# A change to a kernel

A Trainium2 kernel in raw Bass. Each change is traced through the code before it is run; then its result is given, and at the end why.

## The inputs

The reference program's inputs, by name, type and shape:

~~~text
x: float32 [32, 128, 128]
ctx_768: float32 [32, 77, 96]
mask_BxS2_bk0: bool [32, 77]
L0_xattn_Wq: float32 [128, 512]
L0_xattn_Wk: float32 [96, 512]
L0_xattn_Wv: float32 [96, 512]
L0_xattn_Wo: float32 [512, 128]
L0_xattn_bo: float32 [128]
L0_ffn_wg: float32 [128, 8]
L0_ffn_w1: float32 [8, 128, 512]
L0_ffn_b1: float32 [8, 512]
L0_ffn_w2: float32 [8, 512, 128]
L0_ffn_b2: float32 [8, 128]
L1_xattn_Wq: float32 [128, 1024]
L1_xattn_Wk: float32 [96, 1024]
L1_xattn_Wv: float32 [96, 1024]
L1_xattn_Wo: float32 [1024, 128]
L1_xattn_bo: float32 [128]
L1_ffn_router_w: float32 [128, 8]
L1_ffn_w_in: float32 [8, 128, 128]
L1_ffn_b_in: float32 [8, 128]
L1_ffn_w_out: float32 [8, 128, 128]
L1_ffn_b_out: float32 [8, 128]
L2_xattn_Wq: float32 [128, 128]
L2_xattn_bq: float32 [128]
L2_xattn_Wk: float32 [96, 128]
L2_xattn_bk: float32 [128]
L2_xattn_Wv: float32 [96, 128]
L2_xattn_bv: float32 [128]
L2_ffn_router_w: float32 [128, 8]
L2_ffn_router_b: float32 [8]
L2_ffn_w1: float32 [8, 128, 1024]
L2_ffn_w2: float32 [8, 512, 128]
L3_xattn_ln_x_g: float32 [96]
L3_xattn_ln_x_b: float32 [96]
L3_xattn_ln_l_g: float32 [128]
L3_xattn_ln_l_b: float32 [128]
L3_xattn_qn_g: float32 [64]
L3_xattn_kn_g: float32 [64]
L3_xattn_Wq: float32 [128, 128]
L3_xattn_Wkv: float32 [256, 96]
L3_xattn_Wlkv: float32 [256, 128]
L3_xattn_Wo: float32 [128, 128]
L3_xattn_bo: float32 [128]
L3_ffn_w_gate: int32 [384, 128]
L3_ffn_w_up: int32 [384, 128]
L3_ffn_w_down: int32 [128, 384]
~~~

## The kernel

This version passes the check below. Parts that the changes do not touch are left out, as marked.

~~~python
from contextlib import ExitStack
import concourse.bass as bass
from concourse import mybir
F32 = mybir.dt.float32
I32 = mybir.dt.int32
U8 = mybir.dt.uint8
ALU = mybir.AluOpType
ACT = mybir.ActivationFunctionType
AX = mybir.AxisListType
ds = bass.ds
P = 128
NB = 32
D = 128
S2 = 77
DC = 96
HD = 64
NE = 8
G = 4
NG = NB // G
CAP = 2 * NB * P // NE
EPS = 1e-5
RMS_EPS = 1e-8
FLT_MAX = 3.4028234663852886e38
BANK = 512
ENGINES = 4
LAST = 9
def at_least(eng, sem, value):
    if isinstance(value, int) and value <= 0:
        return
    eng.wait_ge(sem, value)
def within(n, low, high):
    return not isinstance(n, int) or low <= n < high
def steps(eng, step, total, head, tail):
    for n in range(head):
        step(n, n % 2)
    with eng.Fori(head // 2, (total - tail) // 2) as i:
        for u in (0, 1):
            step(i * 2 + u, u)
    for n in range(total - tail, total):
        step(n, n % 2)
class Stage:
    def __init__(self, sem):
        self.bn = sem("bn")
        self.mv = sem("mv")
        self.ve = sem("ve")
        self.rstd = sem("rstd")
        self.xn = sem("xn")
        self.bn2 = sem("bn2")
        self.mv2 = sem("mv2")
        self.ve2 = sem("ve2")
        self.rstd2 = sem("rstd2")
        self.xn2 = sem("xn2")
        self.xt_ps = sem("xt_ps")
        self.xt_sb = sem("xt_sb")
        self.xall = sem("xall")
# ... lines 56 to 58 left out
        self.q_ps = sem("q_ps")
        self.q_sb = sem("q_sb")
        self.k_ps = sem("k_ps")
        self.k_sb = sem("k_sb")
        self.v_ps = sem("v_ps")
        self.v_sb = sem("v_sb")
        self.t_ps = sem("t_ps")
        self.t_sb = sem("t_sb")
        self.qkv_ps = sem("qkv_ps")
        self.sq = sem("sq")
        self.ss = sem("ss")
        self.sr = sem("sr")
        self.sr2 = sem("sr2")
        self.qk = sem("qk")
        self.qkt_ps = sem("qkt_ps")
        self.qt_sb = sem("qt_sb")
# ... lines 75 to 83 left out
        self.ex = sem("ex")
# ... lines 85 to 87 left out
        self.pt_ps = sem("pt_ps")
        self.pt_sb = sem("pt_sb")
# ... lines 90 to 92 left out
        self.l_ps = sem("l_ps")
        self.lg = sem("lg")
        self.gate_step = sem("gate_step")
        self.cnt_ps = sem("cnt_ps")
        self.gb = sem("gb")
        self.gt_ps = sem("gt_ps")
        self.gt_sb = sem("gt_sb")
        self.bb_ps = sem("bb_ps")
        self.bb = sem("bb")
        self.w0 = sem("w0")
        self.w1 = sem("w1")
        self.up_ps = sem("up_ps")
        self.act = sem("act")
        self.h = sem("h")
        self.y_ps = sem("y_ps")
        self.added = sem("added")
        self.x = sem("x")
class Loads:
# ... lines 111 to 117 left out
        self.ffn2 = sem("ffn2")
        self.ffn3 = sem("ffn3")
        self.l3 = sem("l3")
        self.ctxn = sem("ctxn")
        self.out = sem("out")
class Constants:
    def __init__(self, sem):
        self.zero = sem("zero")
        self.order = sem("order")
        self.ready = sem("ready")
        self.bias = sem("bias")
def build(nc, t, out):
    with ExitStack() as ctx:
        def sb(name, shape, dt=F32):
            return ctx.enter_context(nc.sbuf_tensor("sb_" + name, shape, dt))
        X = sb("X", [P, NB, D])
        ctxT = sb("ctxT", [DC, NB * S2])
        ident = sb("ident", [P, P])
        raw = sb("raw", [P, 10752])
        work = sb("work", [P, 5600])
        score = sb("score", [P, 2, 16 * S2])
        foldT = sb("foldT", [DC, 16 * P])
        foldV = sb("foldV", [DC, 16 * D])
        ctx_b = sb("ctx_b", [DC, 2, G * S2])
        xn = sb("xn", [P, G, D])
        xnT = sb("xnT", [P, 2, G * P])
# ... lines 144 to 153 left out
        xall = sb("xall", [P, NB * P])
        hid = sb("hid", [P, 2, 4, BANK])
        w1 = sb("w1", [P, 2, 1024])
        w2 = sb("w2", [P, 2, 4, D])
        b1 = sb("b1", [P, 2, 4])
        silu = sb("silu", [P, 2, BANK])
# ... lines 160 to 163 left out
        wr = sb("wr", [P, 3, NE])
        rb = sb("rb", [P, NE])
        lg = sb("lg", [P, NB, NE])
        ga = sb("ga", [P, NB, NE])
        gc = sb("gc", [P, NB, NE])
        pick = sb("pick", [P, NE, 2, NB])
        pref = sb("pref", [P, NE * 2 * NB])
        first = sb("first", [P, NE * 2 * NB])
        gtop = sb("gtop", [P, 2, NB])
        gtmp = sb("gtmp", [P, NB])
        order = sb("order", [P, NE])
        upper = sb("upper", [P, P])
        ones = sb("ones", [P, P])
# ... lines 177 to 181 left out
        sq = sb("sq", [P, 512])
        ss = sb("ss", [P, 8])
        sr = sb("sr", [P, 8])
        sr2 = sb("sr2", [P, 8])
        mask8 = sb("mask8", [P, NB * S2], U8)
        bank = [ctx.enter_context(nc.psum_tensor(f"bank{i}", [P, BANK], F32)) for i in range(8)]
        def sems(kind, prefix):
            return kind(lambda n: ctx.enter_context(nc.semaphore(f"{prefix}_{n}")))
        stage = [sems(Stage, "even"), sems(Stage, "odd")]
        passed = ctx.enter_context(nc.semaphore("passed"))
        phase_done = ctx.enter_context(nc.semaphore("phase_done"))
        loads = sems(Loads, "load")
        const = sems(Constants, "const")
        def phase_start(eng, k):
            if k > 0:
                eng.wait_ge(phase_done, ENGINES * k)
        def clear_last_phase(pool, k):
            if k > 0:
                old = stage[(k - 1) % 2]
                pool.sem_clear(range(old.bn.num, old.x.num + 1))
        def phase_end(eng):
            eng.drain().then_inc(phase_done, 1)
        def tile(n):
            return X[:, ds(n, 1), :].rearrange("p a d -> p (a d)")
        def hold(dve, sem, value):
            dve.wait_ge(sem, value)
            dve.sem_inc(passed, 1)
        def ln_stats(dve, s, n, u, g):
            for i in range(g):
                dve.bn_stats(bnst[:, u, i, :], tile(n * g + i)).then_inc(s.bn, 1)
            hold(dve, s.bn, (n + 1) * g)
            for i in range(g):
                dve.bn_aggr(mv[:, u, i, :], bnst[:, u, i, :]).then_inc(s.mv, 1)
        def ln_rstd(pool, s, n, u, g):
            pool.wait_ge(s.mv, (n + 1) * g)
            pool.tensor_tensor(ve[:, u, 0:g], mv[:, u, 0:g, 1], epss[:, 0:g], ALU.add).then_inc(s.ve, 1)
            pool.wait_ge(s.ve, n + 1)
            pool.tensor_tensor(rstd[:, u, 0:g], ve[:, u, 0:g], mhalf[:, 0:g], ALU.pow).then_inc(s.rstd, 1)
# ... lines 220 to 242 left out
        RING = (4, 5, 6)
# ... lines 244 to 356 left out
            def step(n, u):
                if within(n, 0, NB - 1):
                    ln_rstd(pool, s, n + 1, 1 - u, 1)
                    fetch(n + 1, 1 - u)
# ... lines 361 to 495 left out
            def step(n, u):
                if within(n, 0, NG - 1):
                    ln_rstd(pool, s, n + 1, 1 - u, G)
                    fetch(n + 1, 1 - u)
# ... lines 500 to 636 left out
        KL = S2 + P
# ... lines 638 to 847 left out
        class Ffn:
            def __init__(self, layer, phase, experts, chunks, func, gated, ranks, router, biased):
                self.layer, self.phase, self.experts, self.chunks = layer, phase, experts, chunks
                self.func, self.gated, self.ranks, self.router, self.biased = func, gated, ranks, router, biased
                self.slots = {(4, False): 4, (1, False): 2, (4, True): 2, (3, True): 3}[chunks, gated]
                self.load = (loads.ffn0, loads.ffn1, loads.ffn2, loads.ffn3)[layer]
                self.s = stage[phase % 2]
        def chunk_at(f, g, c):
            return (g * f.chunks + c) % f.slots
        def up_bank(f, slot, half=0):
            return bank[2 * slot + half] if f.gated else bank[slot]
        def over_experts(eng, f, body):
            if f.experts == 1:
                body(0, 0, 0)
# ... lines 862 to 880 left out
        def ffn_pe(pe, f):
# ... lines 882 to 884 left out
            def front(n, u):
                pe.wait_ge(s.xn, n + 1)
                at_least(pe, s.xt_sb, n)
                for i in range(G):
                    ins = pe.transpose(bank[0][:, i * P:(i + 1) * P], xn[:, i, :], ident[:, :])
                ins.then_inc(s.xt_ps, 1)
                if f.ranks:
                    pe.wait_ge(s.xt_sb, n + 1)
                    at_least(pe, s.lg, n - 1)
                    for i in range(G):
                        ins = pe.matmul(bank[1 + u][:, i * NE:(i + 1) * NE], xnT[:, u, i * P:(i + 1) * P],
                                        wr[:, f.layer, :], start=True, stop=True)
                    ins.then_inc(s.l_ps, 1)
            steps(pe, front, NG, 2, 2)
            if f.layer == 0:
                pe.wait_ge(s.gate_step, 16)
                pe.wait_ge(const.ready, 3)
                rhs = pick[:, :, :, :].rearrange("p e k b -> p (e k b)")
                pe.matmul(bank[3][:, :], upper[:, :], rhs, start=True, stop=True)
                pe.matmul(bank[4][:, :], ones[:, :], rhs, start=True, stop=True).then_inc(s.cnt_ps, 1)
            if f.biased:
                def bias(n, u):
                    pe.wait_ge(s.gb, n + 1)
                    at_least(pe, s.gt_sb, n)
                    for i in range(G):
                        ins = pe.transpose(bank[5][0:NE, i * P:(i + 1) * P], gb[:, i * NE:(i + 1) * NE], ident[:, :])
                    ins.then_inc(s.gt_ps, 1)
                    pe.wait_ge(s.gt_sb, n + 1)
                    at_least(pe, s.bb, n)
                    for i in range(G):
# ... lines 915 to 997 left out
            def front(n, u):
                if within(n, 0, NG - 1):
                    ln_rstd(pool, s, n + 1, 1 - u, G)
                pool.wait_ge(s.xt_sb, n + 1)
                pool.tensor_copy(xall[:, ds(n * G * P, G * P)], xnT[:, u, :]).then_inc(s.xall, 1)
            steps(pool, front, NG, 2, 2)
            phase_end(pool)
        def softmax_and_choice(dve, f):
            s = f.s
            done = [0]
            def link(ins):
                done[0] += 1
                ins.then_inc(s.gate_step, 1)
                dve.wait_ge(s.gate_step, done[0])
            def per_expert(ap):
                return ap.unsqueeze(2).to_broadcast([P, NB, NE])
            src = lg[:, :, :]
            dve.wait_ge(s.lg, NG)
            link(dve.reduce_max(gtmp[:, :], src, AX.X))
            link(dve.tensor_tensor(gc[:, :, :], src, per_expert(gtmp[:, :]), ALU.subtract))
            dve.wait_ge(s.ex, 1)
            link(dve.reduce_sum(gtmp[:, :], ga[:, :, :], AX.X))
            link(dve.reciprocal(gtmp[:, :], gtmp[:, :]))
# ... lines 1021 to 1029 left out
                if r + 1 < f.ranks:
                    link(dve.scalar_tensor_tensor(out=ga[:, :, :], in0=chosen, scalar=-2.0, in1=ga[:, :, :],
                                                  op0=ALU.mult, op1=ALU.add))
            if f.layer == 0:
                assert done[0] == 16
                flat = pick[:, :, :, :].rearrange("p e k b -> p (e k b)")
                link(dve.tensor_tensor(gtmp[:, :], gtop[:, 0, :], gtop[:, 1, :], ALU.add))
                link(dve.reciprocal(gtmp[:, :], gtmp[:, :]))
                link(dve.tensor_tensor(gtop[:, :, :], gtop[:, :, :],
                                       gtmp[:, :].unsqueeze(1).to_broadcast([P, 2, NB]), ALU.mult))
                dve.wait_ge(s.cnt_ps, 1)
                link(dve.tensor_tensor_scan(pref[:, :], first[:, :], bank[4][:, :], 0.0, ALU.mult, ALU.add))
                link(dve.tensor_tensor(pref[:, :], pref[:, :], bank[4][:, :], ALU.subtract))
                link(dve.tensor_tensor(pref[:, :], pref[:, :], bank[3][:, :], ALU.add))
                link(dve.tensor_scalar(pref[:, :], pref[:, :], float(CAP), None, ALU.is_le))
                link(dve.tensor_tensor(flat, flat, pref[:, :], ALU.mult))
            out_view = gates[:, :, :]
            for r in range(f.ranks):
                link(dve.tensor_tensor(pick[:, :, r, :], pick[:, :, r, :],
# ... lines 1049 to 1052 left out
            else:
                link(dve.tensor_copy(out_view, pick[:, :, 0, :].rearrange("p e b -> p b e")))
        gate_of = gates[:, :, :].rearrange("p b e -> p (b e)")
        def ffn_dve(dve, f):
            s, C, R = f.s, f.chunks, f.slots
            phase_start(dve, f.phase)
            dve.wait_ge(f.load, 16 * 2)
            ln_stats(dve, s, 0, 0, G)
            ln_apply(dve, s, 0, 0, G, s.xt_ps)
# ... lines 1062 to 1121 left out
        attn = [Attention(0, 0, 8), Attention(1, 2, 16)]
        ffn = [Ffn(0, 1, NE, 4, ACT.Relu, False, 2, True, True),
               Ffn(1, 3, NE, 1, ACT.Gelu_apprx_tanh, False, 2, True, True),
               Ffn(2, 5, NE, 4, ACT.Silu, True, 1, True, False),
               Ffn(3, 8, 1, 3, ACT.Silu, True, 0, False, False)]
# ... lines 1127 to 1129 left out
        def row(ap, e):
            return ap[ds(e, 1)].rearrange("a p n -> (a p) n")
        def expert_w2(ap, e):
            return ap[ds(e, 1)].rearrange("a p c d -> (a p) c d")
# ... lines 1134 to 1159 left out
        def _(sp):
            sp.dma_start(X[:, :, :], t["x"].rearrange("b s d -> s b d")).then_inc(loads.x, 16)
            sp.dma_start(ctxT[:, :], t["ctxT"]).then_inc(loads.x, 16)
            for a in attn:
                q = f"L{a.layer}_"
                sp.dma_start(a.wqT, t[q + "wqT"]).then_inc(a.load, 16)
                sp.dma_start(a.wkT, t[q + "wkT"]).then_inc(a.load, 16)
                sp.dma_start(a.wvT, t[q + "wvT"]).then_inc(a.load, 16)
                sp.dma_start(a.woh, t[q + "wo"]).then_inc(a.load, 16)
                if a.layer == 0:
                    small()
            LAST > 1 and ffn_sp(sp, ffn[0], lambda e: row(t["L0_w1"], e), lambda e: expert_w2(t["L0_w2"], e),
                   lambda e: row(t["L0_b1"], e))
            LAST > 3 and ffn_sp(sp, ffn[1], lambda e: row(t["L1_w1"], e), lambda e: expert_w2(t["L1_w2"], e),
                   lambda e: row(t["L1_b1"], e))
            phase_start(sp, min(LAST, ffn[2].phase))
            sp.dma_start(ctxn, t["ctx"].rearrange("b s c -> s b c")).then_inc(loads.ctxn, 16)
            sp.dma_start(mask8[:, :], t["mask"].partition_broadcast(P)).then_inc(loads.ctxn, 16)
            sp.dma_start(lay3.w1i, t["L3_w1"]).then_inc(loads.ffn3, 16)
            sp.dma_start(lay3.w2i, t["L3_w2"]).then_inc(loads.ffn3, 16)
            LAST > 5 and ffn_sp(sp, ffn[2], lambda e: row(t["L2_w1"], e), lambda e: expert_w2(t["L2_w2"], e),
                   lambda e: row(t["L0_b1"], e))
            phase_start(sp, LAST)
            sp.dma_start(out.rearrange("b s d -> s b d"), X[:, :, :]).then_inc(loads.out, 16)
            sp.wait_ge(loads.out, 16)
        @block.gpsimd
        def _(pool):
            pool.memset(mhalf[:, :], -0.5).then_inc(const.zero, 1)
            pool.memset(ones[:, :], 1.0).then_inc(const.zero, 1)
            pool.memset(epss[:, :], EPS).then_inc(const.zero, 1)
            pool.memset(first[:, :], 1.0).then_inc(const.zero, 1)
            pool.memset(ident[:, :], 0.0).then_inc(const.zero, 1)
            pool.wait_ge(const.zero, 5)
            pool.affine_select(out=ident[:, :], in_=ident[:, :], compare_op=ALU.not_equal, fill=1.0, base=0,
                               pattern=[[-1, P]], channel_multiplier=1).then_inc(const.ready, 1)
            pool.affine_select(out=upper[:, :], in_=ones[:, :], compare_op=ALU.is_ge, fill=0.0, base=0,
                               pattern=[[1, P]], channel_multiplier=-1).then_inc(const.ready, 1)
            pool.memset(first[:, :].rearrange("p (e n) -> p e n", e=NE)[:, :, 0:1], 0.0).then_inc(const.ready, 1)
            for e in range(NE):
                pool.memset(order[:, e:e + 1], float(NE - e)).then_inc(const.order, 1)
            LAST > 0 and attn_pool(pool, attn[0])
            LAST > 1 and ffn_pool(pool, ffn[0])
            LAST > 2 and attn_pool(pool, attn[1])
            LAST > 3 and ffn_pool(pool, ffn[1])
            LAST > 4 and attn2_pool(pool)
            LAST > 5 and ffn_pool(pool, ffn[2])
            LAST > 6 and ctx3_pool(pool)
            LAST > 7 and attn3_pool(pool)
            LAST > 8 and ffn_pool(pool, ffn[3])
        @block.scalar
        def _(act):
            LAST > 0 and attn_act(act, attn[0])
            LAST > 1 and ffn_act(act, ffn[0])
            LAST > 2 and attn_act(act, attn[1])
            LAST > 3 and ffn_act(act, ffn[1])
            LAST > 4 and attn2_act(act)
            LAST > 5 and ffn_act(act, ffn[2])
            LAST > 6 and ctx3_act(act)
            LAST > 7 and attn3_act(act)
            LAST > 8 and ffn_act(act, ffn[3])
        @block.vector
        def _(dve):
            dve.wait_ge(const.bias, 16 * 4)
            dve.wait_ge(const.ready, 3)
            dve.wait_ge(const.order, NE)
            LAST > 0 and attn_dve(dve, attn[0])
            LAST > 1 and ffn_dve(dve, ffn[0])
            LAST > 2 and attn_dve(dve, attn[1])
            LAST > 3 and ffn_dve(dve, ffn[1])
            LAST > 4 and attn2_dve(dve)
            LAST > 5 and ffn_dve(dve, ffn[2])
            LAST > 6 and ctx3_dve(dve)
            LAST > 7 and attn3_dve(dve)
            LAST > 8 and ffn_dve(dve, ffn[3])
        @block.tensor
        def _(pe):
            LAST > 0 and attn_pe(pe, attn[0])
            LAST > 1 and ffn_pe(pe, ffn[0])
            LAST > 2 and attn_pe(pe, attn[1])
            LAST > 3 and ffn_pe(pe, ffn[1])
            LAST > 4 and attn2_pe(pe)
            LAST > 5 and ffn_pe(pe, ffn[2])
            LAST > 6 and ctx3_pe(pe)
            LAST > 7 and attn3_pe(pe)
            LAST > 8 and ffn_pe(pe, ffn[3])
_OUT = (NB, P, D)
def kernel(**inputs):
    import numpy as np
# ... lines 1248 to 1256 left out
    arrays = {
# ... lines 1258 to 1271 left out
        "L3_qn_g": np.tile(a["L3_xattn_qn_g"], 2).reshape(D, 1),
        "L3_kn_g": np.tile(a["L3_xattn_kn_g"], 2).reshape(D, 1),
# ... lines 1274 to 1284 left out
    t = {k: nc.dram_tensor("in_" + k, v.shape, mybir.dt.from_np(v.dtype), kind="ExternalInput").ap()
         for k, v in arrays.items()}
    out = nc.dram_tensor("out_dram", _OUT, F32, kind="ExternalOutput").ap()
# ... lines 1288 to 1290 left out
~~~

## The check

Each version is built for the chip and then run in the instruction-level simulator with its race detector on. The run must end, and the outputs must be finite and agree with the reference within bounds. A version can fail by a data race, a semaphore race, a deadlock, NaN or inf, wrong values, a read of memory that it has not written, or a refusal by the build. The simulator fills memory that was never written with NaN and refuses most reads of bytes that still belong to an earlier tile.

## Change 1, to the kernel above

~~~diff
--- before.py
+++ after.py
@@ -4,6 +4,7 @@
 F32 = mybir.dt.float32
 I32 = mybir.dt.int32
 U8 = mybir.dt.uint8
+U32 = mybir.dt.uint32
 ALU = mybir.AluOpType
 ACT = mybir.ActivationFunctionType
 AX = mybir.AxisListType
@@ -18,26 +19,27 @@
 G = 4
 NG = NB // G
 CAP = 2 * NB * P // NE
+NT = NB + NE - 1
+SPARE = NE * CAP
 EPS = 1e-5
 RMS_EPS = 1e-8
 FLT_MAX = 3.4028234663852886e38
 BANK = 512
 ENGINES = 4
-LAST = 9
 def at_least(eng, sem, value):
     if isinstance(value, int) and value <= 0:
         return
     eng.wait_ge(sem, value)
 def within(n, low, high):
     return not isinstance(n, int) or low <= n < high
-def steps(eng, step, total, head, tail):
+def steps(eng, step, total, head, tail, by=2):
     for n in range(head):
-        step(n, n % 2)
-    with eng.Fori(head // 2, (total - tail) // 2) as i:
-        for u in (0, 1):
-            step(i * 2 + u, u)
+        step(n, n % by)
+    with eng.Fori(head // by, (total - tail) // by) as i:
+        for u in range(by):
+            step(i * by + u, u)
     for n in range(total - tail, total):
-        step(n, n % 2)
+        step(n, n % by)
 class Stage:
     def __init__(self, sem):
         self.bn = sem("bn")
@@ -45,11 +47,6 @@
         self.ve = sem("ve")
         self.rstd = sem("rstd")
         self.xn = sem("xn")
-        self.bn2 = sem("bn2")
-        self.mv2 = sem("mv2")
-        self.ve2 = sem("ve2")
-        self.rstd2 = sem("rstd2")
-        self.xn2 = sem("xn2")
         self.xt_ps = sem("xt_ps")
         self.xt_sb = sem("xt_sb")
         self.xall = sem("xall")
@@ -104,6 +101,15 @@
         self.up_ps = sem("up_ps")
         self.act = sem("act")
         self.h = sem("h")
+        self.zeroed = self.t_ps
+        self.counts = self.t_sb
+        self.in0, self.in1 = self.q_sb, self.k_ps
+        self.in_ps, self.in_sb = self.k_sb, self.v_ps
+        self.ht_ps, self.ht_sb = self.v_sb, self.pt_ps
+        self.y_sb = self.pt_sb
+        self.out0, self.out1 = self.sq, self.ss
+        self.first_added = self.qt_sb
+        self.bn2, self.mv2, self.ve2, self.rstd2, self.xn2 = self.l_ps, self.lg, self.gt_ps, self.gt_sb, self.bb_ps
         self.y_ps = sem("y_ps")
         self.added = sem("added")
         self.x = sem("x")
@@ -120,12 +126,16 @@
         self.l3 = sem("l3")
         self.ctxn = sem("ctxn")
         self.out = sem("out")
+        self.scattered = sem("scattered")
+        self.gathered = [sem(f"gathered{q}") for q in range(4)]
 class Constants:
     def __init__(self, sem):
         self.zero = sem("zero")
         self.order = sem("order")
         self.ready = sem("ready")
         self.bias = sem("bias")
+        self.cleared = sem("cleared")
+        self.slots = sem("slots")
 def build(nc, t, out):
     with ExitStack() as ctx:
         def sb(name, shape, dt=F32):
@@ -136,8 +146,9 @@
         raw = sb("raw", [P, 10752])
         work = sb("work", [P, 5600])
         score = sb("score", [P, 2, 16 * S2])
-        foldT = sb("foldT", [DC, 16 * P])
-        foldV = sb("foldV", [DC, 16 * D])
+        fold = sb("fold", [P, 16 * P + 16 * D])
+        foldT = fold[0:DC, 0:16 * P]
+        foldV = fold[0:DC, 16 * P:]
         ctx_b = sb("ctx_b", [DC, 2, G * S2])
         xn = sb("xn", [P, G, D])
         xnT = sb("xnT", [P, 2, G * P])
@@ -201,6 +212,8 @@
                 pool.sem_clear(range(old.bn.num, old.x.num + 1))
         def phase_end(eng):
             eng.drain().then_inc(phase_done, 1)
+        slots_x = nc.dram_tensor("slots_x", (SPARE + 2 * NB * P, D), F32, kind="Internal").ap()
+        slots_y = nc.dram_tensor("slots_y", (SPARE, D), F32, kind="Internal").ap()
         def tile(n):
             return X[:, ds(n, 1), :].rearrange("p a d -> p (a d)")
         def hold(dve, sem, value):
@@ -852,6 +865,9 @@
                 self.slots = {(4, False): 4, (1, False): 2, (4, True): 2, (3, True): 3}[chunks, gated]
                 self.load = (loads.ffn0, loads.ffn1, loads.ffn2, loads.ffn3)[layer]
                 self.s = stage[phase % 2]
+                self.sorted = layer in (0, 2)
+                self.scatters = {0: 2 * NB, 2: 3 * NB}.get(layer)
+                self.loads = {0: 3, 1: 2, 2: 4, 3: 2}[layer]
         def chunk_at(f, g, c):
             return (g * f.chunks + c) % f.slots
         def up_bank(f, slot, half=0):
@@ -896,12 +912,6 @@
                                         wr[:, f.layer, :], start=True, stop=True)
                     ins.then_inc(s.l_ps, 1)
             steps(pe, front, NG, 2, 2)
-            if f.layer == 0:
-                pe.wait_ge(s.gate_step, 16)
-                pe.wait_ge(const.ready, 3)
-                rhs = pick[:, :, :, :].rearrange("p e k b -> p (e k b)")
-                pe.matmul(bank[3][:, :], upper[:, :], rhs, start=True, stop=True)
-                pe.matmul(bank[4][:, :], ones[:, :], rhs, start=True, stop=True).then_inc(s.cnt_ps, 1)
             if f.biased:
                 def bias(n, u):
                     pe.wait_ge(s.gb, n + 1)
@@ -1011,6 +1021,8 @@
                 dve.wait_ge(s.gate_step, done[0])
             def per_expert(ap):
                 return ap.unsqueeze(2).to_broadcast([P, NB, NE])
+            if f.layer == 2:
+                dve.memset(pick[:, :, 1, :], 0.0).then_inc(s.zeroed, 1)
             src = lg[:, :, :]
             dve.wait_ge(s.lg, NG)
             link(dve.reduce_max(gtmp[:, :], src, AX.X))
@@ -1030,19 +1042,9 @@
                 if r + 1 < f.ranks:
                     link(dve.scalar_tensor_tensor(out=ga[:, :, :], in0=chosen, scalar=-2.0, in1=ga[:, :, :],
                                                   op0=ALU.mult, op1=ALU.add))
-            if f.layer == 0:
-                assert done[0] == 16
-                flat = pick[:, :, :, :].rearrange("p e k b -> p (e k b)")
-                link(dve.tensor_tensor(gtmp[:, :], gtop[:, 0, :], gtop[:, 1, :], ALU.add))
-                link(dve.reciprocal(gtmp[:, :], gtmp[:, :]))
-                link(dve.tensor_tensor(gtop[:, :, :], gtop[:, :, :],
-                                       gtmp[:, :].unsqueeze(1).to_broadcast([P, 2, NB]), ALU.mult))
-                dve.wait_ge(s.cnt_ps, 1)
-                link(dve.tensor_tensor_scan(pref[:, :], first[:, :], bank[4][:, :], 0.0, ALU.mult, ALU.add))
-                link(dve.tensor_tensor(pref[:, :], pref[:, :], bank[4][:, :], ALU.subtract))
-                link(dve.tensor_tensor(pref[:, :], pref[:, :], bank[3][:, :], ALU.add))
-                link(dve.tensor_scalar(pref[:, :], pref[:, :], float(CAP), None, ALU.is_le))
-                link(dve.tensor_tensor(flat, flat, pref[:, :], ALU.mult))
+            if f.sorted:
+                assert done[0] == CHOSEN[f.ranks]
+                return link, done
             out_view = gates[:, :, :]
             for r in range(f.ranks):
                 link(dve.tensor_tensor(pick[:, :, r, :], pick[:, :, r, :],
@@ -1053,6 +1055,394 @@
             else:
                 link(dve.tensor_copy(out_view, pick[:, :, 0, :].rearrange("p e b -> p b e")))
         gate_of = gates[:, :, :].rearrange("p b e -> p (b e)")
+        CHOSEN = {1: 10, 2: 16}
+        sort_ = work[:, 4928:5600]
+        tile_start = sort_[:, 0:NT]
+        spare = sort_[:, 40:40 + 2 * NB]
+        cap_start = sort_[:, 104:104 + NE]
+        tiles_of = sort_[:, 112:112 + NE]
+        base = sort_[:, 120:120 + NE]
+        slot_f = sort_[:, 128:192]
+        keep = sort_[:, 192:256]
+        slot_out = sort_[:, 256:320].bitcast(U32)
+        slot_in = sort_[:, 320:384].bitcast(U32)
+        expert_f = sort_[:, 384:384 + NT]
+        expert_of = sort_[:, 424:424 + NT].bitcast(I32)
+        iota_i = sort_[:, 464:464 + 112].bitcast(I32)
+        slot_g = sort_[:, 576:640]
+        flat = pick[:, :, :, :].rearrange("p e k b -> p (e k b)")
+        w1all = raw[:, 0:NE * 1024]
+        b2all = work[:, 0:NE * D]
+        xin = score[:, :, 0:BANK]
+        yout = silu
+        second = hid[:, :, :, :].rearrange("p a b c -> p (a b c)")
+        tokens = xall[:, :].rearrange("p (b d) -> p b d", d=D)
+        def sorted_front_pe(pe, f):
+            s = f.s
+            phase_start(pe, f.phase)
+            pe.wait_ge(f.load, 16 * f.loads)
+            def front(n, u):
+                pe.wait_ge(s.xn, n + 1)
+                at_least(pe, s.xt_sb, n)
+                for i in range(G):
+                    ins = pe.transpose(bank[0][:, i * P:(i + 1) * P], xn[:, i, :], ident[:, :])
+                ins.then_inc(s.xt_ps, 1)
+                pe.wait_ge(s.xt_sb, n + 1)
+                at_least(pe, s.lg, n - 1)
+                for i in range(G):
+                    ins = pe.matmul(bank[1 + u][:, i * NE:(i + 1) * NE], xnT[:, u, i * P:(i + 1) * P],
+                                    wr[:, f.layer, :], start=True, stop=True)
+                ins.then_inc(s.l_ps, 1)
+            steps(pe, front, NG, 2, 2)
+            pe.wait_ge(s.gate_step, CHOSEN[f.ranks])
+            if f.ranks == 1:
+                pe.wait_ge(s.zeroed, 1)
+            pe.wait_ge(const.ready, 3)
+            pe.matmul(bank[3][:, :], upper[:, :], flat, start=True, stop=True)
+            pe.matmul(bank[4][:, :], ones[:, :], flat, start=True, stop=True).then_inc(s.cnt_ps, 1)
+        def sorted_front_act(act, f):
+            s = f.s
+            phase_start(act, f.phase)
+            def front(n, u):
+                act.wait_ge(s.xt_ps, n + 1)
+                at_least(act, s.l_ps, n - 1)
+                nc.scalar.copy(xnT[:, u, :], bank[0][:, :]).then_inc(s.xt_sb, 1)
+            steps(act, front, NG, 2, 2)
+            act.wait_ge(s.gate_step, 2)
+            nc.scalar.activation(ga[:, :, :], gc[:, :, :], ACT.Exp).then_inc(s.ex, 1)
+        def sorted_front_pool(pool, f):
+            s = f.s
+            phase_start(pool, f.phase)
+            clear_last_phase(pool, f.phase)
+            ln_rstd(pool, s, 0, 0, G)
+            def front(n, u):
+                if within(n, 0, NG - 1):
+                    ln_rstd(pool, s, n + 1, 1 - u, G)
+                pool.wait_ge(s.xn, n + 1)
+                pool.tensor_copy(tokens[:, ds(n * G, G), :], xn[:, :, :]).then_inc(s.xall, 1)
+            steps(pool, front, NG, 2, 2)
+            pool.iota(iota_i[:, 0:NT], [[P, NT]], base=0, channel_multiplier=0).then_inc(s.counts, 1)
+            if f.layer == 0:
+                pool.iota(iota_i[:, 40:104], [[P, 2 * NB]], base=SPARE, channel_multiplier=1).then_inc(s.counts, 1)
+                pool.iota(iota_i[:, 104:112], [[CAP, NE]], base=0, channel_multiplier=0).then_inc(s.counts, 1)
+            pool.wait_ge(s.gate_step, SLOTTED[f.layer])
+            pool.wait_ge(s.xall, NG)
+            pool.wait_ge(const.slots, 16 * (SPARE // (NB * P)))
+            for k in range(f.ranks):
+                for b in range(NB):
+                    c = k * NB + b
+                    pool.indirect_dma_start(slots_x, bass.IndirectOffsetOnAxis(ap=slot_in[:, c:c + 1], axis=0),
+                                            tokens[:, b, :], None).then_inc(loads.scattered, 16)
+        def sorted_back_pool(pool, f, out0, out1):
+            s = f.s
+            pool.wait_ge(loads.scattered, 16 * f.scatters)
+            pool.wait_ge(s.out0, 16 * out0)
+            pool.wait_ge(s.out1, 16 * out1)
+            for b in range(NB):
+                for k in range(f.ranks):
+                    dst = (tokens[:, b, :], second[:, b * D:(b + 1) * D])[k]
+                    c = k * NB + b
+                    pool.indirect_dma_start(dst, None, slots_y,
+                                            bass.IndirectOffsetOnAxis(ap=slot_out[:, c:c + 1], axis=0))\
+                        .then_inc(loads.gathered[b // 8], 16)
+            phase_end(pool)
+        def sorted_front_dve(dve, f):
+            s = f.s
+            phase_start(dve, f.phase)
+            dve.wait_ge(f.load, 16 * f.loads)
+            def normalise(n, u):
+                ln_stats(dve, s, n, u, G)
+                at_least(dve, s.xall, n)
+                ln_apply(dve, s, n, u, G, s.xt_ps)
+            normalise(0, 0)
+            def front(n, u):
+                if within(n, 0, NG - 1):
+                    normalise(n + 1, 1 - u)
+                dve.wait_ge(s.l_ps, n + 1)
+                dst = lg[:, ds(n * G, G), :]
+                src = bank[1 + u][:, 0:G * NE].rearrange("p (g e) -> p g e", g=G)
+                if f.layer == 2:
+                    dve.tensor_tensor(dst, src, rb[:, :].unsqueeze(1).to_broadcast([P, G, NE]), ALU.add)\
+                       .then_inc(s.lg, 1)
+                else:
+                    dve.tensor_copy(dst, src).then_inc(s.lg, 1)
+            steps(dve, front, NG, 2, 2)
+            link, done = softmax_and_choice(dve, f)
+            per_e = pref[:, :].rearrange("p (e n) -> p e n", e=NE)
+            def places():
+                dve.wait_ge(s.cnt_ps, 1)
+                link(dve.tensor_tensor_scan(pref[:, :], first[:, :], bank[4][:, :], 0.0, ALU.mult, ALU.add))
+                if f.layer == 2:
+                    dve.wait_ge(s.counts, 1)
+                    link(dve.tensor_copy(tile_start, iota_i[:, 0:NT]))
+                    cmp = lg[:, :, :].rearrange("p b e -> p (b e)")
+                    link(dve.tensor_copy(slot_g[:, 0:NE], per_e[:, :, 2 * NB - 1]))
+                    c3 = compare.rearrange("p (e t) -> p e t", e=NE)
+                    link(dve.tensor_tensor(c3, slot_g[:, 0:NE].unsqueeze(2).to_broadcast([P, NE, NT]),
+                                           tile_start.unsqueeze(1).to_broadcast([P, NE, NT]), ALU.is_gt))
+                    link(dve.reduce_sum(base, c3, AX.X))
+                    link(dve.tensor_scalar(base, base, float(P), None, ALU.mult))
+                    link(dve.tensor_tensor_scan(tiles_of, ones[:, 0:NE], base, 0.0, ALU.mult, ALU.add))
+                    link(dve.tensor_tensor(base, tiles_of, base, ALU.subtract))
+                    c3 = compare.rearrange("p (t e) -> p t e", e=NE)
+                    link(dve.tensor_tensor(c3, tile_start.unsqueeze(2).to_broadcast([P, NT, NE]),
+                                           tiles_of.unsqueeze(1).to_broadcast([P, NT, NE]), ALU.is_ge))
+                    link(dve.reduce_sum(expert_f, c3, AX.X))
+                    link(dve.tensor_scalar(expert_f, expert_f, float(NE - 1), None, ALU.min))
+                    link(dve.tensor_copy(expert_of, expert_f))
+                else:
+                    dve.wait_ge(s.counts, 3)
+                    link(dve.tensor_copy(spare, iota_i[:, 40:104]))
+                    link(dve.tensor_copy(base, iota_i[:, 104:112]))
+                link(dve.tensor_tensor(pref[:, :], pref[:, :], bank[4][:, :], ALU.subtract))
+                link(dve.tensor_tensor(pref[:, :], pref[:, :], bank[3][:, :], ALU.add))
+            by_choice = flat.rearrange("p (e n) -> p n e", e=NE)
+            places()
+            if f.layer == 0:
+                link(dve.tensor_tensor(gtmp[:, :], gtop[:, 0, :], gtop[:, 1, :], ALU.add))
+                link(dve.reciprocal(gtmp[:, :], gtmp[:, :]))
+                link(dve.tensor_tensor(gtop[:, :, :], gtop[:, :, :],
+                                       gtmp[:, :].unsqueeze(1).to_broadcast([P, 2, NB]), ALU.mult))
+                kept = lg[:, :, :].rearrange("p b e -> p (b e)")
+                link(dve.tensor_tensor(slot_all, pref[:, :], flat, ALU.mult))
+                link(dve.reduce_sum(slot_f, slot_all.rearrange("p (e n) -> p n e", e=NE), AX.X))
+                link(dve.tensor_scalar(keep, slot_f, float(CAP), None, ALU.is_le))
+                link(dve.tensor_tensor(gtop[:, :, :].rearrange("p k b -> p (k b)"),
+                                       gtop[:, :, :].rearrange("p k b -> p (k b)"), keep, ALU.mult))
+            link(dve.tensor_tensor(per_e, per_e, base.unsqueeze(2).to_broadcast([P, NE, 2 * NB]), ALU.add))
+            link(dve.tensor_tensor(flat, flat, pref[:, :], ALU.mult))
+            link(dve.reduce_sum(slot_f, by_choice, AX.X))
+            link(dve.tensor_scalar(slot_f, slot_f, 1.0, None, ALU.subtract))
+            if f.layer == 0:
+                link(dve.tensor_tensor(slot_f, slot_f, keep, ALU.mult))
+                link(dve.tensor_tensor(slot_g, spare, keep, ALU.mult))
+                link(dve.tensor_tensor(slot_g, spare, slot_g, ALU.subtract))
+                link(dve.tensor_tensor(slot_g, slot_f, slot_g, ALU.add))
+                link(dve.tensor_copy(slot_out, slot_f))
+                link(dve.tensor_copy(slot_in, slot_g))
+            else:
+                link(dve.tensor_copy(slot_out[:, 0:NB], slot_f[:, 0:NB]))
+                link(dve.tensor_copy(slot_in[:, 0:NB], slot_f[:, 0:NB]))
+            assert done[0] == SLOTTED[f.layer], done[0]
+        SLOTTED = {0: 38, 2: 30}
+        compare = xin_free = score[:, 1, 512:512 + NE * NT]
+        slot_all = score[:, 1, 512:1024]
+        def sorted_back_dve(dve, f):
+            s = f.s
+            for q in range(4):
+                dve.wait_ge(loads.gathered[q], 16 * f.scatters // 4)
+                for k in range(f.ranks):
+                    if k:
+                        dve.wait_ge(s.first_added, q + 1)
+                    src = (xall, second)[k]
+                    with dve.Fori(q * 8, q * 8 + 8) as b:
+                        x = tile(b)
+                        dve.scalar_tensor_tensor(out=x, in0=src[:, ds(b * D, D)], scalar=gtop[:, k, ds(b, 1)],
+                                                 in1=x, op0=ALU.mult, op1=ALU.add)
+                    if k + 1 < f.ranks:
+                        dve.drain().then_inc(s.first_added, 1)
+            phase_end(dve)
+        N0 = SPARE // BANK
+        def parity_in(s, j):
+            return (s.in0, s.in1)[j % 2]
+        def parity_out(s, j):
+            return (s.out0, s.out1)[j % 2]
+        def sorted0_sp(sp, f):
+            s = f.s
+            phase_start(sp, f.phase)
+            sp.dma_start(b2all.rearrange("p (e d) -> p e d", e=NE), t["L0_b2"].partition_broadcast(P)).then_inc(f.load, 16)
+            def weights(e, p):
+                w = (s.w0, s.w1)[p]
+                sp.dma_start(w1[:, p, 0:4 * P], row(t["L0_w1"], e)).then_inc(w, 16)
+                sp.dma_start(w2[:, p, :, :], expert_w2(t["L0_w2"], e)).then_inc(w, 16)
+                sp.dma_start(b1[:, p, :], row(t["L0_b1"], e)).then_inc(w, 16)
+            def load(m, j):
+                sp.dma_start(xin[:, j % 2, :].rearrange("p (t d) -> p t d", d=D),
+                             slots_x[ds(m * BANK, BANK), :].rearrange("(t p) d -> p t d", p=P))\
+                  .then_inc(parity_in(s, j), 16)
+            weights(0, 0)
+            weights(1, 1)
+            sp.wait_ge(loads.scattered, 16 * f.scatters)
+            load(0, 0)
+            load(1, 1)
+            def step(m, j):
+                if within(m, 0, N0 - 2):
+                    sp.wait_ge(s.in_ps, m + 1)
+                    load(m + 2, j)
+                if within(m, 2, N0 + 2):
+                    sp.wait_ge(s.y_sb, m - 1)
+                    sp.dma_start(slots_y[ds((m - 2) * BANK, BANK), :].rearrange("(t p) d -> p t d", p=P),
+                                 yout[:, j % 2, :].rearrange("p (t d) -> p t d", d=D)).then_inc(parity_out(s, j), 16)
+                if j % 2 == 1 and within(m, 3, N0 - 2):
+                    weights((m + 1) // 2 if isinstance(m, int) else (m - j) // 2 + (j + 1) // 2,
+                            ((j + 1) // 2) % 2)
+            steps(sp, step, N0 + 2, 4, 6, by=4)
+        def sorted0_pe(pe, f):
+            s = f.s
+            sorted_front_pe(pe, f)
+            def turn(m, j):
+                pe.wait_ge(parity_in(s, j), 8 * m + 16 - 8 * (j % 2))
+                at_least(pe, s.in_sb, m)
+                for i in range(4):
+                    ins = pe.transpose(bank[0][:, i * P:(i + 1) * P], xin[:, j % 2, i * P:(i + 1) * P], ident[:, :])
+                ins.then_inc(s.in_ps, 1)
+            turn(0, 0)
+            def step(n, j):
+                u = j % 2
+                if within(n, 0, N0):
+                    p = j // 2
+                    pe.wait_ge((s.w0, s.w1)[p], 12 * (n - j) + 48)
+                    pe.wait_ge(s.in_sb, n + 1)
+                    for c in range(4):
+                        at_least(pe, s.h, 4 * (n - 1) + c + 1)
+                        pe.matmul(bank[1 + c][:, :], w1[:, p, c * P:(c + 1) * P], xnT[:, u, :], start=True, stop=True)\
+                          .then_inc(s.up_ps, 1)
+                if within(n, 0, N0 - 1):
+                    turn(n + 1, j + 1)
+                if within(n, 1, N0 + 1):
+                    p = ((j - 1) % 4) // 2
+                    pe.wait_ge(s.h, 4 * n)
+                    at_least(pe, s.y_sb, n - 2)
+                    for i in range(4):
+                        for c in range(4):
+                            ins = pe.matmul(bank[6 - u][:, i * D:(i + 1) * D], hid[:, 1 - u, c, i * P:(i + 1) * P],
+                                            w2[:, p, c, :], start=(c == 0), stop=(c == 3))
+                    ins.then_inc(s.y_ps, 1)
+            def stepped(n, j):
+                step(n, j)
+            steps(pe, stepped, N0 + 1, 4, 5, by=4)
+            phase_end(pe)
+        def sorted0_act(act, f):
+            s = f.s
+            sorted_front_act(act, f)
+            def turn(m, j):
+                act.wait_ge(s.in_ps, m + 1)
+                at_least(act, s.up_ps, 4 * (m - 1))
+                nc.scalar.copy(xnT[:, j % 2, :], bank[0][:, :]).then_inc(s.in_sb, 1)
+            turn(0, 0)
+            def step(n, j):
+                act.wait_ge((s.w0, s.w1)[j // 2], 12 * (n - j) + 48)
+                at_least(act, s.y_ps, n - 1)
+                for c in range(4):
+                    act.wait_ge(s.up_ps, 4 * n + c + 1)
+                    nc.scalar.activation(hid[:, j % 2, c, :], bank[1 + c][:, :], ACT.Relu,
+                                         bias=b1[:, j // 2, c:c + 1]).then_inc(s.h, 1)
+                if within(n, 0, N0 - 1):
+                    turn(n + 1, j + 1)
+            steps(act, step, N0, 4, 4, by=4)
+            phase_end(act)
+        def sorted0_pool(pool, f):
+            sorted_front_pool(pool, f)
+            sorted_back_pool(pool, f, N0 // 2, N0 // 2)
+        def sorted0_dve(dve, f):
+            s = f.s
+            sorted_front_dve(dve, f)
+            def step(m, j):
+                dve.wait_ge(s.y_ps, m + 1)
+                at_least(dve, parity_out(s, j), 8 * (m - j % 2))
+                e = m // 2 if isinstance(m, int) else (m - j) // 2 + j // 2
+                dve.tensor_tensor(yout[:, j % 2, :].rearrange("p (t d) -> p t d", d=D),
+                                  bank[5 + j % 2][:, :].rearrange("p (t d) -> p t d", d=D),
+                                  b2all[:, ds(e * D, D)].unsqueeze(1).to_broadcast([P, 4, D]), ALU.add)\
+                   .then_inc(s.y_sb, 1)
+            steps(dve, step, N0, 4, 4, by=4)
+            sorted_back_dve(dve, f)
+        def sorted2_sp(sp, f):
+            s = f.s
+            phase_start(sp, f.phase)
+            sp.wait_ge(loads.scattered, 16 * f.scatters)
+            def load(m, u):
+                sp.dma_start(xin[:, u, 0:D], slots_x[ds(m * P, P), :]).then_inc(parity_in(s, u), 16)
+            load(0, 0)
+            load(1, 1)
+            def step(m, u):
+                if within(m, 0, NT - 2):
+                    sp.wait_ge(s.in_ps, m + 1)
+                    load(m + 2, u)
+                if within(m, 2, NT + 2):
+                    sp.wait_ge(s.y_sb, m - 1)
+                    sp.dma_start(slots_y[ds((m - 2) * P, P), :], yout[:, u, 0:D]).then_inc(parity_out(s, u), 16)
+            steps(sp, step, NT + 2, 2, 5)
+        def sorted2_pe(pe, f):
+            s = f.s
+            sorted_front_pe(pe, f)
+            up_w = w1all.rearrange("p (h n) -> p h n", n=BANK)
+            down_w = fold[:, :].rearrange("p (q d) -> p q d", d=D)
+            def turn(m, u):
+                pe.wait_ge(parity_in(s, u), 8 * m + 16 - 8 * u)
+                pe.transpose(bank[0][:, u * P:(u + 1) * P], xin[:, u, 0:D], ident[:, :]).then_inc(s.in_ps, 1)
+            def expert(m):
+                return pe.value_load(expert_of[0:1, ds(m, 1)], min_val=0, max_val=NE - 1)
+            turn(0, 0)
+            def step(n, u):
+                if within(n, 0, NT):
+                    e = expert(n)
+                    pe.wait_ge(s.in_sb, n + 1)
+                    at_least(pe, s.h, n - 1)
+                    for half in (0, 1):
+                        ins = pe.matmul(bank[1 + 2 * u + half][:, :], xnT[:, u, 0:P],
+                                        up_w[:, ds(e * 2 + half, 1), :].rearrange("p a n -> p (a n)"),
+                                        start=True, stop=True)
+                    ins.then_inc(s.up_ps, 1)
+                if within(n, 0, NT - 1):
+                    turn(n + 1, 1 - u)
+                if within(n, 1, NT + 1):
+                    pe.wait_ge(s.h, n)
+                    at_least(pe, s.ht_sb, n - 1)
+                    for c in range(4):
+                        ins = pe.transpose(bank[5][:, c * P:(c + 1) * P], hid[:, 1 - u, 0, c * P:(c + 1) * P],
+                                           ident[:, :])
+                    ins.then_inc(s.ht_ps, 1)
+                if within(n, 2, NT + 2):
+                    e = expert(n - 2)
+                    pe.wait_ge(s.ht_sb, n - 1)
+                    at_least(pe, s.y_sb, n - 3)
+                    for c in range(4):
+                        ins = pe.matmul(bank[6 + u][:, 0:D], hid[:, u, 1, c * P:(c + 1) * P],
+                                        down_w[:, ds(e * 4 + c, 1), :].rearrange("p a n -> p (a n)"),
+                                        start=(c == 0), stop=(c == 3))
+                    ins.then_inc(s.y_ps, 1)
+            steps(pe, step, NT + 2, 4, 3)
+            phase_end(pe)
+        def sorted2_act(act, f):
+            s = f.s
+            sorted_front_act(act, f)
+            def turn(m, u):
+                act.wait_ge(s.in_ps, m + 1)
+                at_least(act, s.up_ps, m - 1)
+                nc.scalar.copy(xnT[:, u, 0:P], bank[0][:, u * P:(u + 1) * P]).then_inc(s.in_sb, 1)
+            turn(0, 0)
+            def step(n, u):
+                if within(n, 0, NT):
+                    act.wait_ge(s.up_ps, n + 1)
+                    at_least(act, s.h, n - 1)
+                    nc.scalar.activation(hid[:, u, 2, :], bank[1 + 2 * u][:, :], ACT.Silu).then_inc(s.act, 1)
+                if within(n, 0, NT - 1):
+                    turn(n + 1, 1 - u)
+                if within(n, 1, NT + 1):
+                    act.wait_ge(s.ht_ps, n)
+                    at_least(act, s.y_ps, n - 2)
+                    nc.scalar.copy(hid[:, 1 - u, 1, :], bank[5][:, :]).then_inc(s.ht_sb, 1)
+            steps(act, step, NT + 1, 4, 4)
+            phase_end(act)
+        def sorted2_pool(pool, f):
+            sorted_front_pool(pool, f)
+            sorted_back_pool(pool, f, (NT + 1) // 2, NT // 2)
+        def sorted2_dve(dve, f):
+            s = f.s
+            sorted_front_dve(dve, f)
+            def step(n, u):
+                if within(n, 0, NT):
+                    dve.wait_ge(s.act, n + 1)
+                    at_least(dve, s.ht_ps, n - 1)
+                    dve.tensor_tensor(hid[:, u, 0, :], bank[2 + 2 * u][:, :], hid[:, u, 2, :], ALU.mult)\
+                       .then_inc(s.h, 1)
+                if within(n, 2, NT + 2):
+                    dve.wait_ge(s.y_ps, n - 1)
+                    at_least(dve, parity_out(s, u), 8 * (n - 2 - u))
+                    dve.tensor_copy(yout[:, u, 0:D], bank[6 + u][:, 0:D]).then_inc(s.y_sb, 1)
+            steps(dve, step, NT + 2, 4, 3)
+            sorted_back_dve(dve, f)
         def ffn_dve(dve, f):
             s, C, R = f.s, f.chunks, f.slots
             phase_start(dve, f.phase)
@@ -1168,22 +1558,30 @@
                 sp.dma_start(a.woh, t[q + "wo"]).then_inc(a.load, 16)
                 if a.layer == 0:
                     small()
-            LAST > 1 and ffn_sp(sp, ffn[0], lambda e: row(t["L0_w1"], e), lambda e: expert_w2(t["L0_w2"], e),
-                   lambda e: row(t["L0_b1"], e))
-            LAST > 3 and ffn_sp(sp, ffn[1], lambda e: row(t["L1_w1"], e), lambda e: expert_w2(t["L1_w2"], e),
+            sp.wait_ge(const.cleared, 1)
+            for i in range(SPARE // (NB * P)):
+                sp.dma_start(slots_x[i * NB * P:(i + 1) * NB * P, :].rearrange("(p r) d -> p (r d)", p=P), xall[:, :])\
+                  .then_inc(const.slots, 16)
+            sorted0_sp(sp, ffn[0])
+            phase_start(sp, ffn[1].phase)
+            sp.dma_start(w1all.rearrange("p (e n) -> p e n", e=NE), t["L2_w1"].rearrange("e p n -> p e n"))\
+              .then_inc(loads.ffn2, 16)
+            sp.dma_start(fold[:, :].rearrange("p (e c d) -> p e c d", e=NE, c=4), t["L2_w2"].rearrange("e p c d -> p e c d"))\
+              .then_inc(loads.ffn2, 16)
+            ffn_sp(sp, ffn[1], lambda e: row(t["L1_w1"], e), lambda e: expert_w2(t["L1_w2"], e),
                    lambda e: row(t["L1_b1"], e))
-            phase_start(sp, min(LAST, ffn[2].phase))
+            phase_start(sp, ffn[2].phase)
             sp.dma_start(ctxn, t["ctx"].rearrange("b s c -> s b c")).then_inc(loads.ctxn, 16)
             sp.dma_start(mask8[:, :], t["mask"].partition_broadcast(P)).then_inc(loads.ctxn, 16)
             sp.dma_start(lay3.w1i, t["L3_w1"]).then_inc(loads.ffn3, 16)
             sp.dma_start(lay3.w2i, t["L3_w2"]).then_inc(loads.ffn3, 16)
-            LAST > 5 and ffn_sp(sp, ffn[2], lambda e: row(t["L2_w1"], e), lambda e: expert_w2(t["L2_w2"], e),
-                   lambda e: row(t["L0_b1"], e))
-            phase_start(sp, LAST)
+            sorted2_sp(sp, ffn[2])
+            phase_start(sp, 9)
             sp.dma_start(out.rearrange("b s d -> s b d"), X[:, :, :]).then_inc(loads.out, 16)
             sp.wait_ge(loads.out, 16)
         @block.gpsimd
         def _(pool):
+            pool.memset(xall[:, :], 0.0).then_inc(const.cleared, 1)
             pool.memset(mhalf[:, :], -0.5).then_inc(const.zero, 1)
             pool.memset(ones[:, :], 1.0).then_inc(const.zero, 1)
             pool.memset(epss[:, :], EPS).then_inc(const.zero, 1)
@@ -1197,51 +1595,51 @@
             pool.memset(first[:, :].rearrange("p (e n) -> p e n", e=NE)[:, :, 0:1], 0.0).then_inc(const.ready, 1)
             for e in range(NE):
                 pool.memset(order[:, e:e + 1], float(NE - e)).then_inc(const.order, 1)
-            LAST > 0 and attn_pool(pool, attn[0])
-            LAST > 1 and ffn_pool(pool, ffn[0])
-            LAST > 2 and attn_pool(pool, attn[1])
-            LAST > 3 and ffn_pool(pool, ffn[1])
-            LAST > 4 and attn2_pool(pool)
-            LAST > 5 and ffn_pool(pool, ffn[2])
-            LAST > 6 and ctx3_pool(pool)
-            LAST > 7 and attn3_pool(pool)
-            LAST > 8 and ffn_pool(pool, ffn[3])
+            attn_pool(pool, attn[0])
+            sorted0_pool(pool, ffn[0])
+            attn_pool(pool, attn[1])
+            ffn_pool(pool, ffn[1])
+            attn2_pool(pool)
+            sorted2_pool(pool, ffn[2])
+            ctx3_pool(pool)
+            attn3_pool(pool)
+            ffn_pool(pool, ffn[3])
         @block.scalar
         def _(act):
-            LAST > 0 and attn_act(act, attn[0])
-            LAST > 1 and ffn_act(act, ffn[0])
-            LAST > 2 and attn_act(act, attn[1])
-            LAST > 3 and ffn_act(act, ffn[1])
-            LAST > 4 and attn2_act(act)
-            LAST > 5 and ffn_act(act, ffn[2])
-            LAST > 6 and ctx3_act(act)
-            LAST > 7 and attn3_act(act)
-            LAST > 8 and ffn_act(act, ffn[3])
+            attn_act(act, attn[0])
+            sorted0_act(act, ffn[0])
+            attn_act(act, attn[1])
+            ffn_act(act, ffn[1])
+            attn2_act(act)
+            sorted2_act(act, ffn[2])
+            ctx3_act(act)
+            attn3_act(act)
+            ffn_act(act, ffn[3])
         @block.vector
         def _(dve):
             dve.wait_ge(const.bias, 16 * 4)
             dve.wait_ge(const.ready, 3)
             dve.wait_ge(const.order, NE)
-            LAST > 0 and attn_dve(dve, attn[0])
-            LAST > 1 and ffn_dve(dve, ffn[0])
-            LAST > 2 and attn_dve(dve, attn[1])
-            LAST > 3 and ffn_dve(dve, ffn[1])
-            LAST > 4 and attn2_dve(dve)
-            LAST > 5 and ffn_dve(dve, ffn[2])
-            LAST > 6 and ctx3_dve(dve)
-            LAST > 7 and attn3_dve(dve)
-            LAST > 8 and ffn_dve(dve, ffn[3])
+            attn_dve(dve, attn[0])
+            sorted0_dve(dve, ffn[0])
+            attn_dve(dve, attn[1])
+            ffn_dve(dve, ffn[1])
+            attn2_dve(dve)
+            sorted2_dve(dve, ffn[2])
+            ctx3_dve(dve)
+            attn3_dve(dve)
+            ffn_dve(dve, ffn[3])
         @block.tensor
         def _(pe):
-            LAST > 0 and attn_pe(pe, attn[0])
-            LAST > 1 and ffn_pe(pe, ffn[0])
-            LAST > 2 and attn_pe(pe, attn[1])
-            LAST > 3 and ffn_pe(pe, ffn[1])
-            LAST > 4 and attn2_pe(pe)
-            LAST > 5 and ffn_pe(pe, ffn[2])
-            LAST > 6 and ctx3_pe(pe)
-            LAST > 7 and attn3_pe(pe)
-            LAST > 8 and ffn_pe(pe, ffn[3])
+            attn_pe(pe, attn[0])
+            sorted0_pe(pe, ffn[0])
+            attn_pe(pe, attn[1])
+            ffn_pe(pe, ffn[1])
+            attn2_pe(pe)
+            sorted2_pe(pe, ffn[2])
+            ctx3_pe(pe)
+            attn3_pe(pe)
+            ffn_pe(pe, ffn[3])
 _OUT = (NB, P, D)
 def kernel(**inputs):
     import numpy as np
~~~

### Trace

**Step 1. Hunks in order.**
- Constants: `NT` = 39, `SPARE` = 8192 (`CAP` = 1024). `LAST` goes, `steps` gains `by`.
- `Stage`: aliases for new roles; `bn2..xn2` become aliases. `Loads` gains `scattered`, `gathered[4]`; `Constants` gains `cleared`, `slots`.
- `foldT`, `foldV` become views of `fold` [P, 4096]; DRAM `slots_x` (16384 rows) and `slots_y` (8192 rows) are added.
- `Ffn` gains `sorted`, `scatters`, `loads`. `ffn_pe` and `softmax_and_choice` lose layer 0's capacity code; the latter returns early when sorted.
- New `sorted_*` functions, with views into `work`, `raw`, `score`, `hid`, `xall`.
- SP: zeroing DMAs out of `xall`, new weight loads. Pool: `memset` of `xall` first. Phase lists call the sorted versions.

**Step 2. Do the aliases break the clear range?** Each alias names a semaphore created earlier, and `x` stays last, so `range(old.bn.num, old.x.num + 1)` still covers them. `counts`=`t_sb`, `in0`=`q_sb`, `y_sb`=`pt_sb` and `first_added`=`qt_sb` are distinct within a sorted phase. Attention's use of `bn2`=`l_ps` is left out. SP's last waits precede its last stores, and Pool waits for those through `out0`, `out1` before ending the phase, so the clear is ordered.

**Step 3. Link counts.** Layer 0: 16, then scan 17, copies 18-19, sub/add 20-21, gates 22-24, slots/keep 25-28, base/product/reduce/minus one 29-32, six more = 38. Layer 2: 10, scan 11, tile table 12-22, sub/add 23-24, four = 28, copies 30. Both match `SLOTTED`.

**Step 4. Slot values.** `upper` is inclusive, so `pref` is a one-based position; subtracting 1.0 gives a row. Layer 0 dropped choices go to `SPARE + 128c + p`, maximum 8192+63*128+127 = 16383, within `slots_x`. Their read row is 0, with a zero gate. Layer 2: at most 32+7 = 39 tiles, 4992 rows, all previously zeroed or written. `base` is end minus own size, and `expert_f` counts the ends at or below the tile start, capped at 7. Finite data throughout.

**Step 5. Layer 0 loops.** `N0` = 16. SP: head 0-3, loop 4-11, tail 12-17. Weights come at m=3 (expert 2, parity 0), 5 (3,1), 7 (4,0), up to 13 (7,1). Before expert 2 overwrites parity 0, `wait_ge(s.y_sb, m - 1)` gives 2, so blocks 0 and 1 are finished. PE at n=4 waits 12*4+48 = 96, two loads of 48. Input waits for m=0,1,2 are 16,16,32. At n=16, p = ((0-1)%4)//2 = 1, expert 7.

Banks: up uses 1-4, freed by `4*(n-1)+c+1`; down uses `6-u`, and `y_sb >= n-2` frees block n-3. `hid` is freed by `y_ps >= n-1`; `xnT` by `up_ps >= 4*(m-1)`. Can it deadlock at expert 1's end? SP m=3 needs `in_ps` 4 (PE step 2's turn) and `y_sb` 2 (PE step 2's down), both before PE step 4 needs expert 2. It advances.

**Step 6. Layer 2 loops.** PE runs 0-3, 4-37, 38-40; SP 0-1, 2-35, 36-40; ACT 0-3, 4-35, 36-39. Turns stop at 38. Do PE and ACT collide in bank 0? Turn n+1 follows `pe.wait_ge(s.in_sb, n + 1)`, so ACT's copy of block n is over. Bank 5 waits `ht_sb >= n-1`, bank 6+u waits `y_sb >= n-3`, banks 1-4 wait `h >= n-1`. `out0` gets 20 stores and `out1` 19, matching (NT+1)//2 and NT//2. `value_load` of `expert_of` sits behind the first `turn(0)`, which depends on scatter and on gate_step 30.

**Step 7. Gathers.** Layer 0 gives each quarter 8*2*16 = 256, waited as 16*16; layer 2 adds 128 for 384 = 16*24. `tokens` is overwritten only after all scatters land; `second` covers `hid` after every store. The second rank's update of `X` waits `first_added` on a drain.

**Step 8. Loads.** `loads.ffn0` now needs 48, the third being `b2all`; `loads.ffn2` needs 64, with `w1all` and `fold`. Whether `raw[:, 0:8192]` in phases 3-5 and `work[:, 0:1024]` in phase 1 meet attention weights, `ctxn` or `lay3` is left out and cannot be settled.

**Step 9. Front of the sorted phase.** Pool copies `xn` to `tokens` and increments `xall`; DVE's `at_least(dve, s.xall, n)` precedes the next `ln_apply`. DVE issues statistics first, so Pool's `ln_rstd(n+1)` is not stuck. `xn` reuse is closed.

**Step 10. Who else touches `xall`?** Pool: `memset(xall)` increments `const.cleared`. SP waits for it, then issues two DMAs, `slots_x[...] <- xall[:, :]`, each adding 16 to `const.slots`. Both read all 4096 columns. The next writer is `pool.tensor_copy(tokens[:, ds(n * G, G), :], xn...)`, the first at n=0 on columns 0-511. Is it behind the DMA reads?

The only wait on `const.slots` is `pool.wait_ge(const.slots, 16 * (SPARE // (NB * P)))`, value 32. It stands after `steps(pool, front, NG, 2, 2)`, after all eight copies. It protects the DRAM zeros from the scatters, not `xall` from the copies. `phase_start(pool, 1)` needs four `phase_done` increments from ACT, DVE, PE and Pool; SP gives none. No hunk adds such a wait to attention.

**Step 11. Can another chain order it?** DVE waits `f.load` 48, including the `b2all` DMA that SP issues later on the same queue. SP issues that without awaiting `const.slots`. The Trainium skill's DMA page says issue order on one queue is not completion order for whole transfers and names the completion semaphore as the ordering an author has. It does say that within one queue of one SDMA engine, an earlier descriptor has finished reading when a later one completes. A chip with both transfers on all 16 engines would likely be safe in time. That is not a semaphore order from the zeroing DMA to the copy, so a detector that counts only semaphores sees an unordered read and write of `xall`.

**Step 12. Weighing.** Loops, counts, banks and slot arithmetic close. The finding is the write-after-read on `xall` between SP's zeroing DMAs and Pool's first `tensor_copy` in phase 1, with its only wait placed too late. Values should stay right, since phase 0 is long. The forecast is a data race, tempered by the possibility that the detector credits the queue's order; the hidden placements in `raw` and `work` add some risk of the same class.

Verdict before the run: it fails with a data race (chance of passing: 36 in 100).

### Result

The version passed the check.

## Why change 1 passed

A near version failed with a semaphore race:

~~~text
SemaphoreRace: Pool (I-1424) drains, which waits for semaphore $183 odd_q_ps to reach 1536, the software DGE's count for the DMAs it queued on it, but the semaphore is at 512 after being decremented or cleared without a dma_reset: on hardware Pool is still waiting (dma_reset the semaphore before clearing it).
~~~

From that version to this one (the hunks that bear on the fault; 6 others are left out):

~~~diff
--- before.py
+++ after.py
@@ -110,5 +104,4 @@
         self.zeroed = self.t_ps
         self.counts = self.t_sb
-        self.scattered = self.q_ps
         self.in0, self.in1 = self.q_sb, self.k_ps
         self.in_ps, self.in_sb = self.k_sb, self.v_ps
@@ -116,6 +109,6 @@
         self.y_sb = self.pt_sb
         self.out0, self.out1 = self.sq, self.ss
-        self.gathered = (self.sr, self.sr2, self.qk, self.qkt_ps)
         self.first_added = self.qt_sb
+        self.bn2, self.mv2, self.ve2, self.rstd2, self.xn2 = self.l_ps, self.lg, self.gt_ps, self.gt_sb, self.bb_ps
         self.y_ps = sem("y_ps")
         self.added = sem("added")
@@ -134,4 +127,6 @@
         self.ctxn = sem("ctxn")
         self.out = sem("out")
+        self.scattered = sem("scattered")
+        self.gathered = [sem(f"gathered{q}") for q in range(4)]
 class Constants:
     def __init__(self, sem):
@@ -872,4 +867,5 @@
                 self.s = stage[phase % 2]
                 self.sorted = layer in (0, 2)
+                self.scatters = {0: 2 * NB, 2: 3 * NB}.get(layer)
                 self.loads = {0: 3, 1: 2, 2: 4, 3: 2}[layer]
         def chunk_at(f, g, c):
@@ -1138,8 +1133,8 @@
                     c = k * NB + b
                     pool.indirect_dma_start(slots_x, bass.IndirectOffsetOnAxis(ap=slot_in[:, c:c + 1], axis=0),
-                                            tokens[:, b, :], None).then_inc(s.scattered, 16)
+                                            tokens[:, b, :], None).then_inc(loads.scattered, 16)
         def sorted_back_pool(pool, f, out0, out1):
             s = f.s
-            pool.wait_ge(s.scattered, 16 * NB * f.ranks)
+            pool.wait_ge(loads.scattered, 16 * f.scatters)
             pool.wait_ge(s.out0, 16 * out0)
             pool.wait_ge(s.out1, 16 * out1)
@@ -1150,5 +1145,5 @@
                     pool.indirect_dma_start(dst, None, slots_y,
                                             bass.IndirectOffsetOnAxis(ap=slot_out[:, c:c + 1], axis=0))\
-                        .then_inc(s.gathered[b // 8], 16)
+                        .then_inc(loads.gathered[b // 8], 16)
             phase_end(pool)
         def sorted_front_dve(dve, f):
@@ -1236,5 +1231,5 @@
             s = f.s
             for q in range(4):
-                dve.wait_ge(s.gathered[q], 16 * 8 * f.ranks)
+                dve.wait_ge(loads.gathered[q], 16 * f.scatters // 4)
                 for k in range(f.ranks):
                     if k:
@@ -1268,5 +1263,5 @@
             weights(0, 0)
             weights(1, 1)
-            sp.wait_ge(s.scattered, 16 * 2 * NB)
+            sp.wait_ge(loads.scattered, 16 * f.scatters)
             load(0, 0)
             load(1, 1)
@@ -1356,5 +1351,5 @@
             s = f.s
             phase_start(sp, f.phase)
-            sp.wait_ge(s.scattered, 16 * NB)
+            sp.wait_ge(loads.scattered, 16 * f.scatters)
             def load(m, u):
                 sp.dma_start(xin[:, u, 0:D], slots_x[ds(m * P, P), :]).then_inc(parity_in(s, u), 16)
~~~

The place most likely to break is the semaphore that Pool's indirect DMAs raise. Layers 0 and 2 run in phases 1 and 5, both on `stage[1]`, and `clear_last_phase` clears that stage in between.

The near version used `self.scattered = self.q_ps`. Layer 0 queues 64 scatters (1024) and layer 2 queues 32 (512), so the software DGE's count is 1536. After the clear, `odd_q_ps` held only 512, as the message says. The message states the rule: such a semaphore must not be cleared without a `dma_reset`.

Here `self.scattered = sem("scattered")` and the `gathered` list sit in `Loads`, outside `range(old.bn.num, old.x.num + 1)`. Waits are cumulative through `self.scatters`: 16*64 = 1024, then 16*96 = 1536; each gather quarter reaches 256, then 384.

The `xall` reuse also holds. Pool's first `tokens` copy waits for `s.xn`. DVE produces it after `dve.wait_ge(f.load, 16 * f.loads)`, whose third load is likely `b2all`, queued behind the zeroing DMAs. The Trainium skill's DMA page says that, within one queue of one SDMA engine, a later descriptor's completion means that earlier ones have finished reading. Both transfers span 128 partitions. That the detector credits exactly this is likely, not shown by a message.

On a chip. No chip run of this version is shown, and a pass in the simulator leaves that open.

The trace in hindsight. Steps 11 and 12 went wrong; what step 10 says of the accesses to `xall` and of the one wait on `const.slots` is true. Step 11 found the chain through `dve.wait_ge(f.load, 16 * f.loads)` and cited the finished-reading guarantee, then set it aside by supposing a detector that counts only semaphores, and step 12 made that the forecast. The hazard is a DMA read before a later write, so finished reading is all it needs; whether the writes to `slots_x` have landed is a separate matter, covered by Pool's wait on `const.slots`. The two 128-partition patterns and the shared SP queue were printed.

Step 2 checked that the aliases stay inside the clear range, but no step asked which semaphores Pool's software DGE raises and whether one is cleared. The printed `.then_inc(loads.scattered, 16)`, `.then_inc(loads.gathered[b // 8], 16)` and `sem_clear` show that they are outside it. Step 7 counted the cumulative gathers correctly, without seeing why they are cumulative. The second suspicion, placements in `raw` and `work`, caused no failure in this version.

To carry over. When Pool-issued DMAs are added to a kernel that clears semaphores between phases, check that theirs lie outside the cleared range, or are reset with `dma_reset`, and that those reused without a reset are awaited at cumulative counts. For a DMA read followed by a later overwrite, check whether a wait on a later DMA of the same queue and engines already proves that the read is finished.
